# A change to a kernel

A Trainium2 kernel in raw Bass for eight cores. Each change is traced through the code before it is run; then its result is given, and at the end why.

## The inputs

From the reference program:

~~~python
kernel_name = 'mk_macaron_d2_jaxref_1024_4e0655'
~~~

The reference program's inputs, by name, type and shape, before any split over the cores:

~~~text
L0_attn_x: float32 [8, 4096, 1024]
L0_attn_c_attn_w: float32 [3072, 1024]
L0_attn_c_attn_b: float32 [3072]
L0_attn_c_proj_w: float32 [1024, 1024]
L0_attn_c_proj_b: float32 [1024]
L0_ffn_W1: float32 [4096, 1024]
L0_ffn_b1: float32 [4096]
L0_ffn_W2: float32 [1024, 4096]
L0_ffn_b2: float32 [1024]
L0_ffn_scale: float32 []
L1_attn_W_in: float32 [1024, 4232]
L1_attn_conv_w: float32 [2176, 16]
L1_attn_conv_b: float32 [2176]
L1_attn_dt_bias: float32 [8]
L1_attn_A_log: float32 [8]
L1_attn_D: float32 [8]
L1_attn_init_states: float32 [8, 256, 64]
L1_attn_norm_w: float32 [2048]
L1_attn_W_out: float32 [2048, 1024]
L1_attn_W_nl: float32 [1024, 1024]
L1_attn_b_nl: float32 [1024]
L1_ffn_w_freq_real: float32 [1024, 1024]
L1_ffn_w_freq_imag: float32 [1024, 1024]
L1_ffn_bias: float32 [1024]
~~~

## The kernel

This version passes the check below. Parts that the changes do not touch are left out, as marked.

~~~python
from contextlib import ExitStack, contextmanager
import numpy as np
import ml_dtypes
import concourse.bass as bass
import concourse.mybir as mybir
from concourse.bass_utils import run_bass_kernel_spmd
F32 = mybir.dt.float32
BF16 = mybir.dt.bfloat16
AF = mybir.ActivationFunctionType
ALU = mybir.AluOpType
AX = mybir.AxisListType
BF = ml_dtypes.bfloat16
D = 1024
T = 4096
# ... lines 15 to 74 left out
    sh["dft_sign"] = _tile_pp(np.where(np.arange(D) <= 512, 1.0, -1.0))
# ... lines 76 to 92 left out
class Sig:
    def __init__(self, g, name, *dims, step=1):
        self.sem = g.nc.alloc_semaphore(name=name)
        g.sems.append(self.sem)
        self.dims = dims
        self.step = step
        self.inc = (self.sem, step)
        self.all = (self.sem, step * int(np.prod(dims)))
    def __call__(self, *idx):
        n = 0
        for i, d in zip(idx, self.dims):
            assert 0 <= i < d
            n = n * d + i
        return (self.sem, (n + 1) * self.step)
def dma_sig(g, name, *dims):
    return Sig(g, name, *dims, step=16)
class Globals:
    def __init__(self, nc, es):
        self.nc, self.es = nc, es
        self.dr, self.sb, self.ps = {}, {}, {}
        self.sems = []
    def retire(self):
# ... lines 115 to 120 stand in the diff
        self.dr[name] = self.nc.dram_tensor(name, list(shape), dt, kind="Internal").ap()
    def S(self, name, shape, dt=F32):
        self.sb[name] = self.es.enter_context(
            self.nc.sbuf_tensor("sb_" + name, list(shape), dt))
        return self.sb[name]
    @contextmanager
    def room(self):
        outer = self.es
        with ExitStack() as es:
            self.es = es
            yield
        self.es = outer
def memory(g):
    g.din("x0", [T, D])
    g.out_t = g.nc.dram_tensor("out", [T, D], F32, kind="ExternalOutput").ap()
# ... lines 136 to 147 left out
    for i in range(4):
        g.din(f"dft_w{i}", [1024, 1024])
    g.din("dft_f", [1024, 1024], BF16)
    g.din("dft_g", [1024, 1024], BF16)
    g.din("dft_sign", [128, 8])
# ... lines 153 to 163 left out
    g.din("bnl_bc", [128, 1024])
    g.dscr("xa_hbm", [T, D])
    g.dscr("xb_hbm", [T, D])
# ... lines 167 to 172 stand in the diff
    g.dscr("dt_hbm", [T, 8])
    g.S("consts", [128, 8])
    g.S("idb", [128, 128], BF16)
# ... lines 176 to 181 stand in the diff
    nc, sb = g.nc, g.sb
    ones = Sig(g, "in_ones", 1)
    cvals = [1e-5, -0.5, 0.5, -1.0, 2.0, 1.0, 30.0, 0.0]
    for i, v in enumerate(cvals):
        nc.const_aps.register(F32, v, sb["consts"][:, i:i + 1])
    with nc.Block() as block:
        @block.gpsimd
        def _(h):
            for i, v in enumerate(cvals):
                h.memset(sb["consts"][:, i:i + 1], v)
            h.memset(sb["onesb"][:, :], 1.0)
            h.memset(sb["idb"][:, :], 1.0)
            h.memset(sb["idf"][:, :], 1.0)
            h.memset(sb["maskb"][:, :], 0.0).then_inc(*ones.inc)
            h.wait_ge(*ones(0))
            for n in ("idb", "idf"):
                h.affine_select(sb[n][:, :], sb[n][:, :], pattern=[[1, 128]],
                                compare_op=ALU.is_equal, fill=0.0, base=0, channel_multiplier=-1)
            h.affine_select(sb["maskb"][:, :], sb["maskb"][:, :], pattern=[[-1, 128]],
                            compare_op=ALU.is_ge, fill=-1e30, base=0, channel_multiplier=1)
class RowNorm:
    def __init__(self, g, tag, nt, src=None, slots=2, rs=None, tile=None, ready=None):
        self.g, self.src, self.slots = g, src, slots
        if src is not None:
            self.xin = g.S(tag + "_xin", [128, slots * 1024])
            self.loaded = [dma_sig(g, tag + f"_x_load{i}", (nt + slots - 1 - i) // slots)
                           for i in range(slots)]
        self.x_of = tile or self.slot
        self.ready = ready or (lambda t: self.loaded[t % self.slots](t // self.slots))
        self.xn = g.S(tag + "_xn", [128, 2 * 1024], BF16)
        self.st = g.S(tag + "_st", [128, 4 * 12])
        self.mv = g.S(tag + "_mv", [128, 4 * 2])
        self.rs_slots = 4 if rs is None else nt
        self.rs = g.S(tag + "_rs", [128, 4 * 2]) if rs is None else rs
        self.stats_done = Sig(g, tag + "_stats", nt, 3)
        self.rooted = Sig(g, tag + "_rooted", nt, 3)
        self.normed = Sig(g, tag + "_normed", nt)
        self.turned = Sig(g, tag + "_turned", nt)
        self.copied = Sig(g, tag + "_copied", nt)
# ... lines 221 to 226 left out
    def load(self, h, t):
        if t >= self.slots:
            h.wait_ge(*self.normed(t - self.slots))
        h.dma_start(out=self.x_of(t), in_=self.src[t * 128:(t + 1) * 128, :]
                    ).then_inc(*self.loaded[t % self.slots].inc)
# ... lines 232 to 240 left out
    def root(self, h, t):
# ... lines 242 to 250 left out
        h.tensor_scalar(nm, mv[:, 0:1], -1.0, rs, op0=ALU.mult,
                        op1=ALU.mult).then_inc(*self.rooted.inc)
    def normal(self, h, t):
        s = (t % 2) * 1024
        rs, nm = self.rs_of(t)
        h.wait_ge(*self.rooted(t, 2))
        if t >= 2:
            h.wait_ge(*self.turned(t - 2))
        h.activation(out=self.xn[:, s:s + 1024], in_=self.x_of(t), func=AF.Identity,
                     scale=rs, bias=nm).then_inc(*self.normed.inc)
    def turn(self, h, t, bank, banks=2):
# ... lines 262 to 264 left out
        if t >= banks:
            h.wait_ge(*self.copied(t - banks))
        for c in range(8):
            tr = h.transpose(pt[:, c * 128:(c + 1) * 128],
                             self.xn[:, s + c * 128:s + (c + 1) * 128], self.g.sb["idb"][:, :])
        tr.then_inc(*self.turned.inc)
# ... lines 271 to 279 stand in the diff
        self.ln = RowNorm(g, tag + "_ln", 32, src=src)
        self.xr = g.S(tag + "_xr", [128, 2 * 1024])
        self.erow = g.S(tag + "_erow", [128, 4 * 1024], BF16)
# ... lines 283 to 285 left out
        self.stage = [self.xr[:, 0:1024], self.xr[:, 1024:2048],
                      self.xlt[1][:, 0:2048].bitcast(F32), self.xlt[1][:, 2048:4096].bitcast(F32)]
# ... lines 288 to 298 left out
        self.h_mm = Sig(g, tag + "_h_mm", 8, 32)
# ... lines 300 to 316 left out
    def gpsimd(self, h):
        for t in range(4):
            self.ln.root(h, t)
        for b in range(8):
# ... lines 321 to 325 left out
                h.tensor_scalar_mul(self.b2, self.b2, 0.5).then_inc(*self.b2_half.inc)
                h.wait_ge(*self.b2_half(0))
            for t in range(b * 4, b * 4 + 4):
# ... lines 329 to 334 stand in the diff
            if n >= 8:
                h.wait_ge(*self.folded(n - 4))
            to, sig, _ = self.place(n)
            h.dma_start(out=to, in_=self.chunk(n)).then_inc(*sig.inc)
# ... lines 339 to 342 left out
        ln.load(h, 0)
        ln.load(h, 1)
# ... lines 345 to 352 left out
        ln.load(h, 2)
        ln.load(h, 3)
# ... lines 355 to 381 left out
        for i in range(2):
            h.wait_ge(*self.r_out[i].all)
    def tensor(self, h):
        ps, ln = self.g.ps, self.ln
        for t in range(4):
            ln.turn(h, t, 6 + t % 2)
        for b in range(8):
            xl = self.xlt[b % 2]
            h.wait_ge(*ln.copied(b * 4 + 3))
            for ht in range(32):
# ... lines 392 to 402 left out
                mm.then_inc(*self.h_mm.inc)
# ... lines 404 to 436 left out
    def scalar(self, h):
        ps, ln = self.g.ps, self.ln
# ... lines 439 to 443 left out
        for b in range(8):
            if b > 0:
                h.wait_ge(*self.o_mm(b - 1, 3, 1))
            for ht in range(32):
                h.wait_ge(*self.h_mm(b, ht))
# ... lines 449 to 454 left out
    def vector(self, h):
        ps, ln = self.g.ps, self.ln
        def copy(t):
            b, i = t // 4, t % 4
            h.wait_ge(*ln.turned(t))
            h.tensor_copy(self.xlt[b % 2][:, :].rearrange("p (c w) -> p c w", c=8)
                          [:, :, i * 128:(i + 1) * 128],
                          ln.copy_in(t, 6 + t % 2)).then_inc(*ln.copied.inc)
# ... lines 463 to 466 left out
        h.wait_ge(*ln.copied(0))
# ... lines 468 to 474 left out
        for n in range(32):
            i, k = n // 8, n % 8
            at, sig, c = self.place(n)
            h.wait_ge(*sig(c))
            h.scalar_tensor_tensor(
                self.w1[:, k * 4096 + i * 1024:k * 4096 + i * 1024 + 1024],
                self.erow[:, i * 1024:(i + 1) * 1024], self.oc[:, k * 8 + i:k * 8 + i + 1],
                at, op0=ALU.mult, op1=ALU.add).then_inc(*self.folded.inc)
        h.wait_ge(*self.e_in[1](0))
        for n in range(32):
            j, c = n // 8, n % 8
            at, sig, k = self.place(32 + n)
            h.wait_ge(*sig(k))
# ... lines 488 to 514 left out
    def run(self):
        with self.g.nc.Block() as block:
            @block.sync
            def _(h):
                self.sync(h)
            @block.gpsimd
            def _(h):
                self.gpsimd(h)
            @block.tensor
            def _(h):
                self.tensor(h)
            @block.scalar
            def _(h):
                self.scalar(h)
            @block.vector
            def _(h):
                self.vector(h)
def phase_qkv(g, kt, src):
    nc, sb, dr, ps = g.nc, g.sb, g.dr, g.ps
# ... lines 534 to 536 left out
    ln = RowNorm(g, "qkv_ln", 32, src=src)
    xlt = [g.S(f"qkv_xlt{i}", [128, 8 * 512], BF16) for i in range(2)]
# ... lines 539 to 560 left out
    with nc.Block() as block:
        @block.gpsimd
        def _(h):
# ... lines 564 to 596 left out
        def _(h):
# ... lines 598 to 630 left out
            for i in range(2):
                h.wait_ge(*q_out[i].all)
                h.wait_ge(*v_out[i].all)
        @block.tensor
        def _(h):
# ... lines 636 to 660 left out
            for b in range(8):
                xl = xlt[b % 2]
                h.wait_ge(*ln.copied(b * 4 + 3))
# ... lines 664 to 690 left out
        def _(h):
            def copy(t):
                h.wait_ge(*ln.turned(t))
                h.activation(out=xlt[t // 4 % 2][:, :].rearrange("p (c w) -> p c w", c=8)
                             [:, :, t % 4 * 128:t % 4 * 128 + 128],
                             in_=ln.copy_in(t, 6 + t % 2),
                             func=AF.Identity).then_inc(*ln.copied.inc)
# ... lines 698 to 702 left out
            for m in range(8):
                for half in range(2):
                    n = m * 2 + half
                    h.wait_ge(*f_mm(m, half))
                    h.activation(out=wv[:, m * 1024 + half * 512:m * 1024 + half * 512 + 512],
                                 in_=ps[n % 4][:, :], func=AF.Identity).then_inc(*f_act.inc)
            for b in range(8):
# ... lines 710 to 712 left out
                for i in range(4):
# ... lines 714 to 716 left out
                    for half in range(2):
                        h.wait_ge(*v_mm(t, half))
                        h.activation(out=vst[:, (t % 2) * 1024 + half * 512:
                                             (t % 2) * 1024 + half * 512 + 512],
                                     in_=ps[4 + half][:, :],
                                     func=AF.Identity).then_inc(*v_act.inc)
# ... lines 723 to 727 left out
        def _(h):
# ... lines 729 to 736 left out
            for half in range(2):
                h.wait_ge(*b_mm(half))
                h.scalar_tensor_tensor(g.attn_b[:, half * 512:half * 512 + 512], ps[4 + half][:, :],
                                       1.0 / 32.0, g.attn_b[:, half * 512:half * 512 + 512],
                                       op0=ALU.mult, op1=ALU.add).then_inc(*b_add.inc)
            for b in range(8):
                for i in range(4):
# ... lines 744 to 746 left out
                    for qk in range(2):
# ... lines 748 to 755 left out
                        for j, (src_ps, bias, cs_) in enumerate(
                                ((lo, blo, cos), (hi, bhi, sin), (hi, bhi, cos), (lo, blo, sin))):
                            h.scalar_tensor_tensor(tmp[qk * 4 + j][:, :], src_ps[:, :], bias, cs_,
                                                   op0=ALU.add, op1=ALU.mult).then_inc(*rot.inc)
                    if b < 7:
                        ln.stats(h, b * 4 + 4 + i)
def phase_softmax(g, kt, src, dst):
    nc, sb, dr, ps = g.nc, g.sb, g.dr, g.ps
    NT, N1 = 32, 16
    units = []
    for tq in range(NT):
        cut = 4 * ((tq + 8) // 8) if tq >= N1 else tq + 1
        units.append((tq, 0, cut))
        if cut < tq + 1:
            units.append((tq, cut, tq + 1))
    NU = len(units)
    banks, of_unit = [], []
    for u, (tq, k0, k1) in enumerate(units):
        of_unit.append([])
        for k in range(k0, k1, 4):
            of_unit[u].append(len(banks))
            banks.append((u, k, min(k1, k + 4)))
    NB = len(banks)
    last_of = {tq: u for u, (tq, _, _) in enumerate(units)}
# ... lines 780 to 782 left out
    q = g.S("sm_q", [128, 4 * 1024], BF16)
    p = g.S("sm_p", [128, 2 * 2048], BF16)
    pt = g.S("sm_pt", [128, 2 * 512], BF16)
# ... lines 786 to 791 stand in the diff
    def x_of(t):
        return xo[:, (t % 4) * 1024:(t % 4) * 1024 + 1024]
# ... lines 794 to 805 left out
    copied = Sig(g, "sm_copied", NB)
# ... lines 807 to 811 left out
    o_pre = Sig(g, "sm_o_pre", NT - N1)
    o_add = Sig(g, "sm_o_add", NT, 2)
# ... lines 814 to 819 stand in the diff
                            [:, i * 4:(i + 1) * 4, :]).then_inc(*v_in[i].inc)
# ... lines 821 to 829 stand in the diff
                    h.dma_start(out=q[:, (t % 4) * 1024:(t % 4) * 1024 + 1024],
                                in_=dr["q_hbm"][t]).then_inc(*q_in[t % 4].inc)
                    if t >= 4:
                        h.wait_ge(*x_out[t % 4](t // 4 - 1))
                    h.dma_start(out=x_of(t), in_=src[t * 128:(t + 1) * 128, :]
                                ).then_inc(*x_in[t % 4].inc)
                if t >= 2:
                    h.wait_ge(*o_add(t - 2, 1))
                    h.dma_start(out=dst[(t - 2) * 128:(t - 1) * 128, :], in_=x_of(t - 2)
# ... lines 839 to 844 stand in the diff
                tq, k0, k1 = units[u]
                if k0 == 0:
                    h.wait_ge(*q_in[tq % 4](tq // 4))
                for j, n in enumerate(of_unit[u]):
                    _, a, e = banks[n]
# ... lines 850 to 855 left out
                    for c in range(8):
                        mm = h.matmul(ps[j][:, 0:w],
                                      q[:, (tq % 4) * 1024 + c * 128:(tq % 4) * 1024 + c * 128 + 128],
                                      kt[:, c * T + a * 128:c * T + e * 128],
                                      start=(c == 0), stop=(c == 7 and not diag))
                    if diag:
                        mm = h.matmul(ps[j][:, w - 128:w], sb["idb"][:, :], sb["maskb"][:, :],
                                      start=False, stop=True)
                    mm.then_inc(*s_mm.inc)
            def turn(n):
# ... lines 866 to 869 left out
                if n >= 2:
                    h.wait_ge(*copied(n - 2))
                for k in range(e - a):
                    c0 = (u % 2) * 2048 + j * 512 + k * 128
# ... lines 874 to 876 left out
            def out(n):
                u, a, e = banks[n]
                h.wait_ge(*copied(n))
                h.wait_ge(*v_in[a // 4](0))
                for half in range(2):
# ... lines 882 to 886 left out
                    for k in range(a, e):
                        c0 = (n % 2) * 512 + (k - a) * 128
# ... lines 889 to 904 left out
        def _(h):
            for u in range(NU):
                tq = units[u][0]
                ns = of_unit[u]
                h.wait_ge(*um(u, 1))
                for j, n in enumerate(ns):
                    w = (banks[n][2] - banks[n][1]) * 128
                    c0 = (u % 2) * 2048 + j * 512
                    h.activation(out=p[:, c0:c0 + w], in_=ps[j][:, 0:w], func=AF.Exp,
                                 bias=col(u, NM), accum_out=col(u, BS + j)).then_inc(*ex.inc)
                if second(u):
                    h.activation(out=col(u, CR), in_=col(u - 1, UM), func=AF.Exp,
                                 bias=col(u, NM)).then_inc(*cr.inc)
                    for half in range(2):
                        if tq > N1:
                            h.wait_ge(*o_pre(tq - N1 - 1))
                        h.wait_ge(*o_mm(of_unit[u - 1][-1], half))
                        h.activation(out=o0[:, half * 512:half * 512 + 512], in_=ps[4 + half][:, :],
                                     func=AF.Identity).then_inc(*o_cp.inc)
        @block.vector
        def _(h):
# ... lines 926 to 940 left out
            def copy(n):
# ... lines 942 to 945 left out
                h.tensor_copy(pt[:, (n % 2) * 512:(n % 2) * 512 + w],
                              ps[6 + n % 2][:, :].bitcast(BF16)[:, 0:w]).then_inc(*copied.inc)
            def finish(u):
# ... lines 949 to 963 left out
                else:
                    d = tq - N1
                    h.wait_ge(*cr(d))
                    h.scalar_tensor_tensor(col(u, US), col(u - 1, US), col(u, CR), col(u, US),
                                           op0=ALU.mult, op1=ALU.add).then_inc(*fin2.inc)
# ... lines 969 to 973 left out
                    h.tensor_tensor(col(u, CS), col(u, CR), col(u, RS),
                                    op=ALU.mult).then_inc(*fin2.inc)
# ... lines 976 to 978 left out
                    h.scalar_tensor_tensor(x_of(tq), o0[:, :], col(u, CS), x_of(tq),
                                           op0=ALU.mult, op1=ALU.add).then_inc(*o_pre.inc)
                    h.wait_ge(*o_pre(d))
                for half in range(2):
                    h.wait_ge(*o_mm(ns[-1], half))
                    xh = x_of(tq)[:, half * 512:half * 512 + 512]
                    h.scalar_tensor_tensor(xh, ps[4 + half][:, :], col(u, RS), xh,
                                           op0=ALU.mult, op1=ALU.add).then_inc(*o_add.inc)
            maxes(0)
            for u in range(NU):
# ... lines 989 to 991 left out
                if u + 1 < NU:
                    maxes(u + 1)
# ... lines 994 to 1098 stand in the diff
    add = Sig(g, "sp_add", NT, 2)
    ln2 = RowNorm(g, "sp_ln2", NT, tile=ln.x_of, ready=lambda t: add(t, 1), rs=lnrs)
    hb = g.S("sp_hb", [128, 1024])
    xl1 = [g.S(f"sp_xl{i}", [128, 1024], BF16) for i in range(2)]
    wz = g.S("sp_wz", [128, 8 * 2048], BF16)
    wdt = g.S("sp_wdt", [128, 8 * 8], BF16)
    zst = g.S("sp_zst", [128, 2 * 2048], BF16)
    dtb = g.S("sp_dtb", [128, 8])
# ... lines 1107 to 1112 stand in the diff
    hbd = Sig(g, "sp_half_b", 1)
    xb = Sig(g, "sp_x_bias", NT)
    mm_ = Sig(g, "sp_mm", NT, 2)
# ... lines 1116 to 1122 left out
    with nc.Block() as block:
        @block.sync
        def _(h):
# ... lines 1126 to 1131 left out
            for t in range(2):
                ln.load(h, t)
            h.dma_start(out=hb[:, :], in_=dr["bsp_bc"]).then_inc(*small[0].inc)
# ... lines 1135 to 1140 stand in the diff
                    h.dma_start(out=dst[(t - 2) * 128:(t - 1) * 128, :], in_=ln.x_of(t - 2)
                                ).then_inc(*out[(t - 2) % NS].inc)
                if t + 4 < NT:
# ... lines 1144 to 1146 left out
                    ln.load(h, t + 4)
# ... lines 1148 to 1150 left out
                z_store(s)
            h.wait_ge(*dt_add(NT - 1))
            h.dma_start(out=dr["dt_hbm"].rearrange("(b m r) h -> m b r h", m=128, r=8),
# ... lines 1154 to 1159 stand in the diff
                h.wait_ge(*z_out[i].all)
        @block.gpsimd
        def _(h):
            def bias(t):
                h.wait_ge(*ln.normed(t))
                h.tensor_tensor(ln.x_of(t), ln.x_of(t), hb[:, :], op=ALU.add).then_inc(*xb.inc)
            for i in range(4):
                h.dma_start(out=wzv[:, :, i * 512:(i + 1) * 512],
                            in_=win[:, :, i * 512:(i + 1) * 512]).then_inc(*wl[i].inc)
            h.dma_start(out=wdt[:, :].rearrange("p (k w) -> p k w", k=8),
                        in_=win[:, :, 4224:4232]).then_inc(*wl[4].inc)
            ln.root(h, 0)
            ln.root(h, 1)
            h.wait_ge(*small[0](0))
            h.tensor_scalar_mul(hb[:, :], hb[:, :], 0.5).then_inc(*hbd.inc)
            h.wait_ge(*hbd(0))
            ln.root(h, 2)
            bias(0)
            h.dma_start(out=wbc[:, :].rearrange("p (k w) -> p k w", k=8),
                        in_=win[:, :, 4096:4224]).then_inc(*wl[5].inc)
            for i in range(2):
                h.dma_start(out=wx[i][:, :].rearrange("p (k w) -> p k w", k=8),
                            in_=win[:, :, 2048 + i * 512:2560 + i * 512]).then_inc(*wl[6 + i].inc)
            for t in range(NT):
                if t + 1 < NT:
                    bias(t + 1)
                ln2.root(h, t)
                if t + 3 < NT:
                    ln.root(h, t + 3)
            for i in range(5, 8):
                h.wait_ge(*wl[i](0))
        @block.tensor
        def _(h):
            def z(s):
# ... lines 1194 to 1208 left out
                    h.wait_ge(*dt_add(s - 1))
                for k in range(8):
                    mm = h.matmul(ps[5][:, 0:8],
# ... lines 1212 to 1218 stand in the diff
                if t < NT:
                    h.wait_ge(*ln.copied(t))
                    for half in range(2):
                        if t > 0:
                            h.wait_ge(*add(t - 1, half))
# ... lines 1224 to 1227 left out
                        mm.then_inc(*mm_.inc)
                if t > 0:
                    ln2.turn(h, t - 1, 7, 1)
                if t >= 8:
                    if t % 8 == 0:
                        h.wait_ge(*ln2.copied(t - 1))
# ... lines 1234 to 1237 left out
        def _(h):
            def copy(t):
                h.wait_ge(*ln.turned(t))
                if t >= 2:
                    h.wait_ge(*mm_(t - 2, 1))
                h.activation(out=xl1[t % 2][:, :], in_=ps[6][:, :].bitcast(BF16),
                             func=AF.Identity).then_inc(*ln.copied.inc)
            def silu(s):
                for q in range(4):
                    n = s * 4 + q
                    h.wait_ge(*z_mm(s, q))
                    if q == 0 and s >= 2:
                        h.wait_ge(*z_out[s % 2](s // 2 - 1))
# ... lines 1251 to 1259 stand in the diff
                if t + 2 < NT:
                    ln.normal(h, t + 2)
                if t >= 8:
                    silu(t - 8)
                ln2.normal(h, t)
            for s in range(NT - 8, NT):
                silu(s)
        @block.vector
        def _(h):
            def copy2(t):
                b, i = t // 8, t % 8
                h.wait_ge(*ln2.turned(t))
                h.tensor_copy(xlv[:, :, b, :, i * 16:i * 16 + 16],
                              ln2.copy_in(t, 7).rearrange("p k (m r) -> p k r m", r=8)
                              ).then_inc(*ln2.copied.inc)
            def dt(s):
# ... lines 1276 to 1278 left out
                h.tensor_tensor(dtp[:, s * 8:s * 8 + 8], ps[5][:, 0:8], dtb[:, :],
                                op=ALU.add).then_inc(*dt_add.inc)
            for t in range(3):
                ln.stats(h, t)
            for t in range(NT + 1):
                if t < NT:
                    h.wait_ge(*xb(t))
                    for half in range(2):
                        xh = ln.x_of(t)[:, half * 512:half * 512 + 512]
                        h.wait_ge(*mm_(t, half))
                        h.scalar_tensor_tensor(xh, ps[half][:, :], 0.5, xh,
                                               op0=ALU.mult, op1=ALU.add).then_inc(*add.inc)
# ... lines 1291 to 1299 left out
def phase_conv(g, xlt, wbc, wx, dtraw):
    nc, sb, dr, ps = g.nc, g.sb, g.dr, g.ps
# ... lines 1302 to 1336 left out
    with nc.Block() as block:
        @block.sync
        def _(h):
            h.dma_start(out=wk[:, :], in_=dr["convw_band"]).then_inc(*small[0].inc)
            h.dma_start(out=cb[:, :], in_=dr["convb_bc"]).then_inc(*small[1].inc)
            h.dma_start(out=dtraw[:, :].rearrange("p (c h) -> p c h", h=8),
                        in_=dr["dt_hbm"].rearrange("(c p) h -> p c h", p=128)
                        ).then_inc(*small[2].inc)
            for u, (i, b) in enumerate(units):
                h.wait_ge(*c_act(last_q(u)))
                w = 512 if parts[i] < 4 else 192
                c0 = parts[i] * 512
                h.dma_start(out=dr["xs_hbm"][b * 1024:(b + 1) * 1024, c0:c0 + w].rearrange(
                            "(m r) w -> m r w", r=8),
                            in_=stg[u % 2][:, 0:8 * w].rearrange("p (r w) -> p r w", r=8)
                            ).then_inc(*st_out[u % 2].inc)
            h.wait_ge(*small[2](0))
            for i in range(2):
                h.wait_ge(*st_out[i].all)
        @block.gpsimd
        def _(h):
            for u, (i, b) in enumerate(units):
                ng = wide(i) // 16
                xv = xg[u % 2][:, :].rearrange("p (g m) -> p g m", g=32)
                if u >= 2:
                    h.wait_ge(*c_mm(last_q(u - 2)))
                if b == 0:
                    h.memset(xv[:, 0:ng, 0:2], 0.0).then_inc(*hist.inc)
                else:
                    xo = xg[1 - u % 2][:, :].rearrange("p (g m) -> p g m", g=32)
                    h.wait_ge(*tr_cp(t_no[u - 1, ng // 8 - 1]))
                    h.tensor_copy(xv[:, 0:ng, 0:2], xo[:, 0:ng, 128:130]).then_inc(*hist.inc)
                if b == 3 and i in (1, 2):
                    h.wait_ge(*in_mm(u, 7))
                    h.dma_start(out=wv[i], in_=win[:, :, 2048 + (parts[i] + 2) * 512:
                                                   2560 + (parts[i] + 2) * 512]
                                ).then_inc(*wl[i - 1].inc)
        @block.tensor
        def _(h):
# ... lines 1376 to 1387 left out
            def turn(u, k):
# ... lines 1389 to 1395 left out
                for j in range(8):
                    c0 = (k * 8 + j) * 128
# ... lines 1398 to 1400 left out
            def conv(u, q):
# ... lines 1402 to 1410 left out
                for j in range(4):
                    gr = q * 4 + j
                    for s in range(3):
                        c0 = (gr * 3 + s) * 128
# ... lines 1415 to 1432 left out
        def _(h):
# ... lines 1434 to 1471 left out
        def _(h):
# ... lines 1473 to 1493 left out
            def bias(u, q):
# ... lines 1495 to 1499 left out
                c0 = parts[i] * 512 + q * 64
# ... lines 1501 to 1523 left out
def phase_ssd(g, src, dst, lnrs, dtraw):
    nc, sb, dr, ps = g.nc, g.sb, g.dr, g.ps
# ... lines 1526 to 1544 left out
    gm = g.S("sd_gm", [128, 128])
# ... lines 1546 to 1549 left out
    mm_ = g.S("sd_m", [128, 1024], BF16)
# ... lines 1551 to 1569 left out
    def part(base, j):
# ... lines 1571 to 1616 left out
    ln = RowNorm(g, "sd_ln", NC, tile=x_of, ready=lambda t: x_add(t, 1))
# ... lines 1618 to 1634 left out
    before = {u: freed[uses[i - 2][0]](*uses[i - 2][1:]) for i, u in enumerate(uses) if i >= 2}
# ... lines 1636 to 1638 left out
    with nc.Block() as block:
        @block.sync
        def _(h):
# ... lines 1642 to 1694 left out
        def _(h):
# ... lines 1696 to 1796 left out
        def _(h):
# ... lines 1798 to 1805 left out
            def turn_bc(n):
                x0 = (n % 3) * 2240 + 2048
# ... lines 1808 to 1867 left out
            def turn_g(n, k):
                pt = turn_round(("gt", n, k))
                h.wait_ge(*gate(n, 3))
                for c in range(8):
                    c0 = (n % 2) * 2048 + (k * 8 + c) * 128
# ... lines 1873 to 1887 left out
            def turn_t(n):
                pt = turn_round(("tt", n, 0))
                h.wait_ge(*t_done(n, 1))
                for c in range(8):
                    c0 = (n % 2) * 1024 + c * 128
# ... lines 1893 to 1895 left out
            def nonlin(n, half):
# ... lines 1897 to 1900 left out
                for c in range(8):
                    c0 = (n % 2) * 1024 + c * 128
# ... lines 1903 to 1906 left out
            def spectral(n, half):
# ... lines 1908 to 1911 left out
                for c in range(8):
                    c0 = (n % 2) * 1024 + c * 128
# ... lines 1914 to 1972 left out
        def _(h):
# ... lines 1974 to 1993 left out
            def turned(n, k):
# ... lines 1995 to 1997 left out
                c0 = (n % 2) * 2048 + k * 1024
# ... lines 1999 to 2031 left out
            for n in range(NI):
# ... lines 2033 to 2066 left out
                if n < 2:
                    for w in range(n * 8, n * 8 + 8):
                        h.wait_ge(*wo_in[w % NX](w // NX))
                        h.activation(out=wo[:, w * 1024:(w + 1) * 1024], in_=x_of(w),
                                     func=AF.Identity, scale=nw[:, w:w + 1]).then_inc(*wo_fold.inc)
        @block.vector
        def _(h):
# ... lines 2074 to 2083 left out
            def make_ce(n):
# ... lines 2085 to 2088 left out
                h.tensor_tensor(heads(ce, n % 2), heads(el),
                                ctd[:, :].unsqueeze(1).broadcast_to([128, 8, 128]),
                                op=ALU.mult).then_inc(*ce_done.inc)
# ... lines 2092 to 2102 left out
            def make_gm(n):
# ... lines 2104 to 2106 left out
                h.tensor_tensor(gm[:, :], ps[7][:, 0:128], tri[:, :],
                                op=ALU.mult).then_inc(*gm_done.inc)
            def gated(n, q):
# ... lines 2110 to 2115 left out
                c0 = (n % 2) * 2048 + q * 512
                h.tensor_tensor(gy[:, c0:c0 + 512], ps[bank_of["y", n, q]][:, :],
                                sz[:, c0:c0 + 512], op=ALU.mult).then_inc(*gate.inc)
# ... lines 2119 to 2128 left out
            def soft(n, j):
# ... lines 2130 to 2132 left out
                c0 = (n % 2) * 1024 + j * 512
                h.scalar_tensor_tensor(tk[:, c0:c0 + 512], ps[3 + 3 * j][:, :], rt[:, n:n + 1],
                                       ot[:, j * 512:(j + 1) * 512], op0=ALU.mult,
                                       op1=ALU.mult).then_inc(*t_done.inc)
# ... lines 2137 to 2142 left out
            def residual(k, half):
# ... lines 2144 to 2146 left out
                h.scalar_tensor_tensor(xh, ps[bank_of["nl", k, half]][:, :],
                                       lnrs[:, 2 * k + 1:2 * k + 2], xh, op0=ALU.add,
                                       op1=ALU.add).then_inc(*x_add.inc)
            def last(k, half):
# ... lines 2151 to 2153 left out
                h.scalar_tensor_tensor(xh, ps[bank_of["f", k, half]][:, :], 0.5, xh, op0=ALU.mult,
                                       op1=ALU.add).then_inc(*f_add.inc)
            def split(base, v, rest, first):
                w = v.rearrange("p (c h) -> p c h", h=8)
                r = rest.rearrange("p (c h) -> p c h", h=8)
                h.tensor_copy(part(base, 0), w).then_inc(*pro_v.inc)
                h.wait_ge(*pro_v(first))
                h.tensor_tensor(r, w, part(base, 0), op=ALU.subtract).then_inc(*pro_v.inc)
                h.wait_ge(*pro_v(first + 1))
                h.tensor_copy(part(base, 1), r).then_inc(*pro_v.inc)
                h.wait_ge(*pro_v(first + 2))
                h.tensor_tensor(r, r, part(base, 1), op=ALU.subtract).then_inc(*pro_v.inc)
                h.wait_ge(*pro_v(first + 3))
                h.tensor_copy(part(base, 2), r).then_inc(*pro_v.inc)
# ... lines 2168 to 2170 left out
            h.scalar_tensor_tensor(scr[2], dtraw[:, :], 0.0, scr[1], op0=ALU.max,
                                   op1=ALU.add).then_inc(*pro_v.inc)
            h.wait_ge(*pro_v(1))
            h.scalar_tensor_tensor(scr[3].rearrange("p (c h) -> p c h", h=8),
                                   scr[2].rearrange("p (c h) -> p c h", h=8), -1.0,
                                   ea.unsqueeze(1).broadcast_to([128, 32, 8]), op0=ALU.mult,
                                   op1=ALU.mult).then_inc(*pro_v.inc)
# ... lines 2178 to 2182 left out
            h.tensor_tensor(scr2[1], scr[0], scr2[0], op=ALU.subtract).then_inc(*pro_v.inc)
# ... lines 2184 to 2187 left out
            h.tensor_tensor(wv[:, :], scr2[1], ps[1][:, 0:256], op=ALU.add).then_inc(*pro_v.inc)
# ... lines 2189 to 2228 left out
def build_program():
    nc = bass.Bass("TRN2", target_bir_lowering=False, dynamic_dma_scratch_size=16384)
    with ExitStack() as es:
        g = Globals(nc, es)
        memory(g)
        phase_init(g)
# ... lines 2235 to 2241 stand in the diff
            g.S("attn_b", [128, 1024])
            g.attn_b = g.sb["attn_b"]
            with g.room():
                phase_qkv(g, kt, xa)
                g.retire()
# ... lines 2247 to 2274 stand in the diff
    nc = build_program()
    in_maps = []
    for i in range(8):
        m = dict(sh)
        m.update(per_core[i])
        in_maps.append(m)
# ... lines 2281 to 2283 left out
~~~

## The check

Each version is built for the chip and then run in the instruction-level simulator with its race detector on. The run must end, and the outputs must be finite and agree with the reference within bounds. A version can fail by a data race, a semaphore race, a deadlock, NaN or inf, wrong values, a read of memory that it has not written, or a refusal by the build. The simulator fills memory that was never written with NaN and refuses most reads of bytes that still belong to an earlier tile.

## Change 1, to the kernel above

~~~diff
--- before.py
+++ after.py
@@ -115,6 +115,12 @@
         self.nc.clear_and_free_semaphores(self.sems)
         self.sems = []
         self.nc.all_engine_barrier()
+    def keep(self, sig):
+        self.sems.remove(sig.sem)
+        return sig
+    def last_use(self, sig):
+        self.sems.append(sig.sem)
+        return sig
     def din(self, name, shape, dt=F32):
         self.dr[name] = self.nc.dram_tensor(name, list(shape), dt, kind="ExternalInput").ap()
     def dscr(self, name, shape, dt=F32):
@@ -167,6 +173,7 @@
     g.dscr("eo_hbm", [16, 1024], BF16)
     g.dscr("q_hbm", [32, 128, 1024], BF16)
     g.dscr("v_hbm", [T, D], BF16)
+    g.dscr("x1_hbm", [1024, 1024], BF16)
     g.dscr("m_hbm", [1024, 1024], BF16)
     g.dscr("sz_hbm", [T, 2048], BF16)
     g.dscr("xs_hbm", [T, 2240], BF16)
@@ -176,6 +183,8 @@
     g.S("idf", [128, 128])
     g.S("onesb", [128, 128], BF16)
     g.S("maskb", [128, 128], BF16)
+    g.S("mamba_rs", [128, 64])
+    g.S("mamba_dt", [128, 256])
     for i in range(8):
         g.ps[i] = g.es.enter_context(g.nc.psum_tensor(f"p{i}", [128, 512], F32))
 def phase_init(g):
@@ -271,9 +280,9 @@
     def copy_in(self, t, bank):
         return self.g.ps[bank][:, :].bitcast(BF16).rearrange("p (c w) -> p c w", c=8)
 class Ffn0:
-    def __init__(self, g, tag, src, dst):
-        self.g, self.src, self.dst = g, src, dst
-        self.w1 = g.S(tag + "_w1", [128, 8 * 4096], BF16)
+    def __init__(self, g, tag, src, dst, w1, late=None):
+        self.g, self.src, self.dst, self.late = g, src, dst, late
+        self.w1 = w1
         self.w2 = g.S(tag + "_w2", [128, 32 * 1024], BF16)
         self.ht = g.S(tag + "_ht", [128, 32 * 512], BF16)
         self.xlt = [g.S(tag + f"_xlt{i}", [128, 8 * 512], BF16) for i in range(2)]
@@ -329,6 +338,9 @@
                 xr = self.xr[:, (t % 2) * 1024:(t % 2) * 1024 + 1024]
                 h.wait_ge(*self.r_in[t % 2](t // 2))
                 h.tensor_tensor(xr, xr, self.b2, op=ALU.add).then_inc(*self.r_bias.inc)
+                if t == 29 and self.late:
+                    h.wait_ge(*self.h_mm(7, 31))
+                    self.late(h, self.w1)
     def sync(self, h):
         dr, ln = self.g.dr, self.ln
         def weights(n):
@@ -786,6 +798,15 @@
     xo = g.S("sm_x", [128, 4 * 1024])
     o0 = g.S("sm_o0", [128, 1024])
     st = g.S("sm_st", [128, 4 * 32])
+    fw = g.S("sm_fold_w", [128, 4 * 1024])
+    fx = g.S("sm_fold_x", [128, 2 * 1024], BF16)
+    fs = g.S("sm_fold_sign", [128, 8])
+    fs_in = dma_sig(g, "sm_fold_sign_load", 1)
+    fw_in = [dma_sig(g, f"sm_fold_load{i}", 8) for i in range(4)]
+    fold = Sig(g, "sm_fold", 8, 4)
+    flip = Sig(g, "sm_fold_flip", 2)
+    fx_out = [dma_sig(g, f"sm_fold_store{i}", 4) for i in range(2)]
+    fold_at = {10 + 2 * k: k for k in range(8)}
     BM, UM, NM, BS, US, CR, RS, CS = 0, 4, 5, 8, 12, 13, 14, 15
     def col(u, k, n=1):
         return st[:, (u % 4) * 32 + k:(u % 4) * 32 + k + n]
@@ -814,6 +835,27 @@
     with nc.Block() as block:
         @block.gpsimd
         def _(h):
+            def weight_fold(k):
+                a = [fw[:, i * 1024:(i + 1) * 1024] for i in range(4)]
+                x1 = fx[:, (k % 2) * 1024:(k % 2) * 1024 + 1024]
+                for i in range(4):
+                    h.wait_ge(*fw_in[i](k))
+                if k == 4:
+                    h.wait_ge(*fs_in(0))
+                    for i in (1, 3):
+                        h.tensor_scalar(a[i], a[i], fs[:, 4:5], None,
+                                        op0=ALU.mult).then_inc(*flip.inc)
+                    h.wait_ge(*flip(1))
+                op = ALU.add if k <= 4 else ALU.subtract
+                h.tensor_tensor(a[1], a[0], a[1], op=op).then_inc(*fold.inc)
+                h.tensor_tensor(a[3], a[2], a[3], op=op).then_inc(*fold.inc)
+                h.wait_ge(*fold(k, 1))
+                if k >= 2:
+                    h.wait_ge(*fx_out[k % 2](k // 2 - 1))
+                h.tensor_tensor(x1[:, 0:513], a[1][:, 0:513], a[3][:, 0:513],
+                                op=ALU.add).then_inc(*fold.inc)
+                h.tensor_tensor(x1[:, 513:1024], a[1][:, 513:1024], a[3][:, 513:1024],
+                                op=ALU.subtract).then_inc(*fold.inc)
             for i in range(8):
                 h.dma_start(out=v[:, i * 4096:(i + 1) * 4096].rearrange("p (t d) -> p t d", t=4),
                             in_=dr["v_hbm"].rearrange("(t p) d -> p t d", p=128)
@@ -821,9 +863,24 @@
             for t in range(NT):
                 h.wait_ge(*x_in[t % 4](t // 4))
                 h.tensor_tensor(x_of(t), x_of(t), g.attn_b[:, :], op=ALU.add).then_inc(*x_b.inc)
+                if t in fold_at:
+                    weight_fold(fold_at[t])
         @block.sync
         def _(h):
+            h.dma_start(out=fs[:, :], in_=dr["dft_sign"]).then_inc(*fs_in.inc)
             for t in range(NT + 2):
+                if t - 1 in fold_at:
+                    k = fold_at[t - 1]
+                    h.wait_ge(*fold(k, 3))
+                    h.dma_start(out=dr["x1_hbm"][k * 128:(k + 1) * 128, :],
+                                in_=fx[:, (k % 2) * 1024:(k % 2) * 1024 + 1024]
+                                ).then_inc(*fx_out[k % 2].inc)
+                if t + 1 in fold_at:
+                    k = fold_at[t + 1]
+                    for i in range(4):
+                        h.dma_start(out=fw[:, i * 1024:(i + 1) * 1024],
+                                    in_=dr[f"dft_w{i}"][k * 128:(k + 1) * 128, :]
+                                    ).then_inc(*fw_in[i].inc)
                 if t < NT:
                     if t >= 4:
                         h.wait_ge(*s_mm(of_unit[last_of[t - 4]][-1]))
@@ -839,6 +896,8 @@
                                 ).then_inc(*x_out[(t - 2) % 4].inc)
             for i in range(4):
                 h.wait_ge(*x_out[i].all)
+            for i in range(2):
+                h.wait_ge(*fx_out[i].all)
         @block.tensor
         def _(h):
             def scores(u):
@@ -994,105 +1053,13 @@
                 for n in ns[2:]:
                     copy(n)
                 finish(u)
-def phase_dft(g, mm_):
-    nc, dr, ps = g.nc, g.dr, g.ps
-    x1 = g.S("dft_x1", [128, 8 * 1024], BF16)
-    fm = g.S("dft_fm", [128, 8 * 1024], BF16)
-    gm = g.S("dft_gm", [128, 8 * 1024], BF16)
-    ut = g.S("dft_ut", [128, 8 * 1024], BF16)
-    part = [g.S(f"dft_part{i}", [128, 2 * 1024]) for i in range(4)]
-    sg = g.S("dft_sign", [128, 8])
-    sgl = dma_sig(g, "dft_sign_load", 1)
-    tabs = [dma_sig(g, f"dft_table_load{i}", 1) for i in range(2)]
-    pl = [[dma_sig(g, f"dft_part_load{i}_{s}", 4) for s in range(2)] for i in range(4)]
-    fold = Sig(g, "dft_fold", 8, 4)
-    u_mm = Sig(g, "dft_u_mm", 8, 2)
-    u_cp = Sig(g, "dft_u_copy", 8, 2)
-    m_mm = Sig(g, "dft_m_mm", 8, 2)
-    m_cp = Sig(g, "dft_m_copy", 8, 2)
-    ms = dma_sig(g, "dft_m_store", 1)
-    with nc.Block() as block:
-        @block.sync
-        def _(h):
-            h.dma_start(out=sg[:, :], in_=dr["dft_sign"]).then_inc(*sgl.inc)
-            for k in range(8):
-                for i in range(4):
-                    if k >= 2:
-                        h.wait_ge(*fold(k - 2, 3))
-                    h.dma_start(out=part[i][:, (k % 2) * 1024:(k % 2) * 1024 + 1024],
-                                in_=dr[f"dft_w{i}"][k * 128:(k + 1) * 128, :]
-                                ).then_inc(*pl[i][k % 2].inc)
-            h.wait_ge(*m_cp(7, 1))
-            h.dma_start(out=dr["m_hbm"].rearrange("(k p) n -> p k n", p=128),
-                        in_=mm_[:, :].rearrange("p (k n) -> p k n", k=8)).then_inc(*ms.inc)
-            h.wait_ge(*ms(0))
-        @block.gpsimd
-        def _(h):
-            for i, (t, n) in enumerate(((fm, "dft_f"), (gm, "dft_g"))):
-                h.dma_start(out=t[:, :].rearrange("p (k n) -> p k n", k=8),
-                            in_=dr[n].rearrange("(k p) n -> p k n", p=128)).then_inc(*tabs[i].inc)
-        @block.vector
-        def _(h):
-            h.wait_ge(*sgl(0))
-            for k in range(8):
-                s = (k % 2) * 1024
-                a = [p[:, s:s + 1024] for p in part]
-                for i in range(4):
-                    h.wait_ge(*pl[i][k % 2](k // 2))
-                h.scalar_tensor_tensor(a[1], a[1], sg[:, k:k + 1], a[0], op0=ALU.mult,
-                                       op1=ALU.add).then_inc(*fold.inc)
-                h.scalar_tensor_tensor(a[3], a[3], sg[:, k:k + 1], a[2], op0=ALU.mult,
-                                       op1=ALU.add).then_inc(*fold.inc)
-                h.wait_ge(*fold(k, 1))
-                h.tensor_tensor(x1[:, k * 1024:k * 1024 + 513], a[1][:, 0:513], a[3][:, 0:513],
-                                op=ALU.add).then_inc(*fold.inc)
-                h.tensor_tensor(x1[:, k * 1024 + 513:(k + 1) * 1024], a[1][:, 513:1024],
-                                a[3][:, 513:1024], op=ALU.subtract).then_inc(*fold.inc)
-        @block.tensor
-        def _(h):
-            h.wait_ge(*tabs[0](0))
-            for k in range(8):
-                h.wait_ge(*fold(k, 3))
-            for m in range(8):
-                for half in range(2):
-                    n = m * 2 + half
-                    if n >= 4:
-                        h.wait_ge(*u_cp((n - 4) // 2, n % 2))
-                    for k in range(8):
-                        mm = h.matmul(ps[n % 4][:, :],
-                                      x1[:, k * 1024 + m * 128:k * 1024 + m * 128 + 128],
-                                      fm[:, k * 1024 + half * 512:k * 1024 + half * 512 + 512],
-                                      start=(k == 0), stop=(k == 7))
-                    mm.then_inc(*u_mm.inc)
-            h.wait_ge(*tabs[1](0))
-            for m in range(8):
-                for half in range(2):
-                    n = m * 2 + half
-                    if n >= 4:
-                        h.wait_ge(*m_cp((n - 4) // 2, n % 2))
-                    for k in range(8):
-                        if n == 0:
-                            h.wait_ge(*u_cp(k, 1))
-                        mm = h.matmul(ps[4 + n % 4][:, :],
-                                      ut[:, k * 1024 + m * 128:k * 1024 + m * 128 + 128],
-                                      gm[:, k * 1024 + half * 512:k * 1024 + half * 512 + 512],
-                                      start=(k == 0), stop=(k == 7))
-                    mm.then_inc(*m_mm.inc)
-        @block.scalar
-        def _(h):
-            for m in range(8):
-                for half in range(2):
-                    h.wait_ge(*u_mm(m, half))
-                    c0 = m * 1024 + half * 512
-                    h.activation(out=ut[:, c0:c0 + 512], in_=ps[(m * 2 + half) % 4][:, :],
-                                 func=AF.Identity).then_inc(*u_cp.inc)
-            for m in range(8):
-                for half in range(2):
-                    h.wait_ge(*m_mm(m, half))
-                    c0 = m * 1024 + half * 512
-                    h.activation(out=mm_[:, c0:c0 + 512], in_=ps[4 + (m * 2 + half) % 4][:, :],
-                                 func=AF.Identity).then_inc(*m_cp.inc)
-def phase_spectral(g, m, src, dst, xlt, lnrs, wbc, wx):
+def load_tables(g, late):
+    def load(h, to):
+        for i, n in enumerate(("x1_hbm", "dft_f", "dft_g")):
+            h.dma_start(out=to[:, i * 8192:(i + 1) * 8192].rearrange("p (k n) -> p k n", k=8),
+                        in_=g.dr[n].rearrange("(k p) n -> p k n", p=128)).then_inc(*late[i].inc)
+    return load
+def phase_spectral(g, m, src, dst, xlt, lnrs, wbc, wx, tabs):
     nc, sb, dr, ps = g.nc, g.sb, g.dr, g.ps
     NT, NS = 32, 6
     ln = RowNorm(g, "sp_ln", NT, src=src, slots=NS)
@@ -1107,6 +1074,12 @@
     dtp = g.S("sp_dtp", [128, 256])
     wzv = wz[:, :].rearrange("p (k w) -> p k w", k=8)
     win = dr["w_in"].rearrange("(k p) w -> p k w", p=128)
+    x1, fm, gm, ut = [xlt[:, i * 8192:(i + 1) * 8192] for i in range(4)]
+    u_mm = Sig(g, "sp_u_mm", 8, 2)
+    u_cp = Sig(g, "sp_u_copy", 8, 2)
+    m_mm = Sig(g, "sp_m_mm", 8, 2)
+    m_cp = Sig(g, "sp_m_copy", 8, 2)
+    ms = dma_sig(g, "sp_m_store", 1)
     xlv = xlt[:, :].rearrange("p (k b r m) -> p k b r m", k=8, b=4, r=8)
     small = [dma_sig(g, f"sp_small{i}", 1) for i in range(2)]
     wl = [dma_sig(g, f"sp_w_load{i}", 1) for i in range(8)]
@@ -1135,6 +1108,9 @@
             h.dma_start(out=dtb[:, :], in_=dr["dtb_bc"]).then_inc(*small[1].inc)
             for t in range(2, 4):
                 ln.load(h, t)
+            h.wait_ge(*m_cp(7, 1))
+            h.dma_start(out=dr["m_hbm"].rearrange("(k p) n -> p k n", p=128),
+                        in_=m[:, :].rearrange("p (k n) -> p k n", k=8)).then_inc(*ms.inc)
             for t in range(NT + 2):
                 if t >= 2:
                     h.wait_ge(*add(t - 2, 1))
@@ -1154,6 +1130,7 @@
                         in_=dtp[:, :].rearrange("p (b r h) -> p b r h", b=4, r=8)
                         ).then_inc(*dt_out.inc)
             h.wait_ge(*dt_out(0))
+            h.wait_ge(*ms(0))
             for i in range(NS):
                 h.wait_ge(*out[i].all)
             for i in range(2):
@@ -1212,7 +1189,34 @@
                                   xlv[:, k, b, r, :],
                                   wdt[:, k * 8:k * 8 + 8], start=(k == 0), stop=(k == 7))
                 mm.then_inc(*dt_mm.inc)
+            def half_of_table(w, k, half):
+                return w[:, k * 1024 + half * 512:k * 1024 + half * 512 + 512]
+            h.wait_ge(*tabs[0](0))
+            h.wait_ge(*tabs[1](0))
+            for n in range(16):
+                i, half = n // 2, n % 2
+                if n >= 4:
+                    h.wait_ge(*u_cp((n - 4) // 2, half))
+                for k in range(8):
+                    mm = h.matmul(ps[n % 4][:, :], x1[:, k * 1024 + i * 128:k * 1024 + i * 128 + 128],
+                                  half_of_table(fm, k, half), start=(k == 0), stop=(k == 7))
+                mm.then_inc(*u_mm.inc)
             ln.turn(h, 0, 6, 1)
+            h.wait_ge(*tabs[2](0))
+            for n in range(16):
+                i, half = n // 2, n % 2
+                if n == 2:
+                    h.wait_ge(*ln.copied(0))
+                if n >= 4:
+                    h.wait_ge(*m_cp((n - 4) // 2, half))
+                for k in range(8):
+                    if n == 0:
+                        h.wait_ge(*u_cp(k, 1))
+                    mm = h.matmul(ps[4 + n % 4][:, :],
+                                  ut[:, k * 1024 + i * 128:k * 1024 + i * 128 + 128],
+                                  half_of_table(gm, k, half), start=(k == 0), stop=(k == 7))
+                mm.then_inc(*m_mm.inc)
+            h.wait_ge(*m_cp(7, 1))
             for t in range(NT + 1):
                 if t + 1 < NT:
                     ln.turn(h, t + 1, 6, 1)
@@ -1251,9 +1255,18 @@
                     c0 = (s % 2) * 2048 + q * 512
                     h.activation(out=zst[:, c0:c0 + 512], in_=ps[2 + n % 3][:, :],
                                  func=AF.Silu).then_inc(*z_act.inc)
-            ln.normal(h, 0)
+            for n in range(16):
+                h.wait_ge(*u_mm(n // 2, n % 2))
+                h.activation(out=ut[:, n * 512:n * 512 + 512], in_=ps[n % 4][:, :],
+                             func=AF.Identity).then_inc(*u_cp.inc)
+                if n == 11:
+                    ln.normal(h, 0)
             copy(0)
             ln.normal(h, 1)
+            for n in range(16):
+                h.wait_ge(*m_mm(n // 2, n % 2))
+                h.activation(out=m[:, n * 512:n * 512 + 512], in_=ps[4 + n % 4][:, :],
+                             func=AF.Identity).then_inc(*m_cp.inc)
             for t in range(NT):
                 if t + 1 < NT:
                     copy(t + 1)
@@ -2235,7 +2248,7 @@
         g.retire()
         x0, xa, xb = g.dr["x0"], g.dr["xa_hbm"], g.dr["xb_hbm"]
         with g.room():
-            Ffn0(g, "f0a", x0, xa).run()
+            Ffn0(g, "f0a", x0, xa, g.S("f0a_w1", [128, 8 * 4096], BF16)).run()
             g.retire()
         with g.room():
             kt = g.S("kt", [128, 8 * T], BF16)
@@ -2247,28 +2260,25 @@
             with g.room():
                 phase_softmax(g, kt, xa, xb)
                 g.retire()
+        tabs = [g.keep(dma_sig(g, f"table_load{i}", 1)) for i in range(3)]
+        lnrs, dtraw = g.sb["mamba_rs"], g.sb["mamba_dt"]
         with g.room():
-            Ffn0(g, "f0b", xb, xa).run()
-            g.retire()
+            xlt = g.S("mamba_xlt", [128, 8 * T], BF16)
+            with g.room():
+                Ffn0(g, "f0b", xb, xa, xlt, load_tables(g, tabs)).run()
+                g.retire()
+            wbc = g.S("mamba_wbc", [128, 8 * 128], BF16)
+            wx = [g.S(f"mamba_wx{i}", [128, 8 * 512], BF16) for i in range(2)]
+            with g.room():
+                m = g.S("spectral_m", [128, 8 * 1024], BF16)
+                tabs = [g.last_use(t) for t in tabs]
+                phase_spectral(g, m, xa, xb, xlt, lnrs, wbc, wx, tabs)
+                g.retire()
+            with g.room():
+                phase_conv(g, xlt, wbc, wx, dtraw)
+                g.retire()
         with g.room():
-            lnrs = g.S("mamba_rs", [128, 64])
-            dtraw = g.S("mamba_dt", [128, 256])
-            with g.room():
-                xlt = g.S("mamba_xlt", [128, 8 * T], BF16)
-                wbc = g.S("mamba_wbc", [128, 8 * 128], BF16)
-                wx = [g.S(f"mamba_wx{i}", [128, 8 * 512], BF16) for i in range(2)]
-                with g.room():
-                    m = g.S("spectral_m", [128, 8 * 1024], BF16)
-                    with g.room():
-                        phase_dft(g, m)
-                        g.retire()
-                    phase_spectral(g, m, xa, xb, xlt, lnrs, wbc, wx)
-                    g.retire()
-                with g.room():
-                    phase_conv(g, xlt, wbc, wx, dtraw)
-                    g.retire()
-            with g.room():
-                phase_ssd(g, xb, g.out_t, lnrs, dtraw)
+            phase_ssd(g, xb, g.out_t, lnrs, dtraw)
     return nc
 def kernel(**inputs):
     sh, per_core = host_prep(inputs)
~~~

### Trace

1. Hunks in order.
- `keep` and `last_use` move a semaphore out of and into `g.sems`.
- New DRAM `x1_hbm`; `mamba_rs` (256 B) and `mamba_dt` (1024 B) become persistent.
- `Ffn0` takes `w1` and `late`; its gpsimd loop calls `late` at t = 29.
- Softmax gains `fw`, `fx`, `fs`, five semaphore groups, a gpsimd `weight_fold` and sync loads and stores.
- `phase_dft` goes; `load_tables` arrives.
- Spectral gains u and m products in banks 0-3 and 4-7, with operands held in quarters of `xlt`, plus an m store.
- `build_program` re-nests rooms.

2. Does `keep` leave a semaphore cleared too early or never? `dma_sig` appends three semaphores to `g.sems` and `keep` removes them, so the retire after `Ffn0` f0b leaves them alone. `last_use` re-adds them before `phase_spectral`, whose retire clears them. Each receives 16 once, and the tensor engine waits for 16 on all three before that retire. Closed.

3. Space in `Ffn0`, per partition: w1 65536, w2 65536, ht 32768, two xlt 16384, ln xin 8192, xn 4096, st/mv/rs 256, xr 8192, erow 8192, making 209152. Persistent: consts 32, idb 256, idf 512, onesb 256, maskb 256, then mamba 1280, making 2592. Total 211744. The usable size is 224 KiB less 16 KiB of scratch, about 208 KiB, so about 1,100 B remain for lines 283-285. Those lines are left out. `oc` is indexed up to 7*8+7, about 256 B. `b2` as a separate 4096 B tile would already have overflowed the passing version (210464 + 4096), so it must be a view. Nothing printed exceeds the limit, though the margin is small.

4. Space in softmax: kt 64 KiB, attn_b 4, v 64, q 8, p 8, pt 2, xo 16, o0 4, st 0.5, new fw 16 and fx 4, plus about 2.6 of persistent tiles: about 193 KiB. This fits with room for small unseen tiles.

5. `late`: it overwrites `w1` while f0b may still read it? It waits `h_mm(7, 31)`, value 256, the last hidden-layer group. MATMULs complete in order, so all reads of `w1` have ended. The vector writes to it (`folded`) precede those matmuls.
Can the wait deadlock? At t = 29 in b = 7 gpsimd has yet to add biases 30 and 31. Reaching h_mm(7,31) needs `ln.copied(31)` and the o outputs of block 6, whose rows are at most 27. The root calls for later rows are in left-out lines 321-325; the four-row prologue shows roots running at least four rows ahead, which puts root(31) no later than t = 27. No cycle is visible.

6. The loads are read only after f0b's block. Their destination is `mamba_xlt`, allocated in the outer room, so the inner room's exit does not free it. wbc and wx take the freed inner bytes, not these. Source `x1_hbm` was completed in softmax by `fx_out[i].all`. Tensor waits tabs[0] and tabs[1] before u and tabs[2] before m, as the Trainium skill requires for DMA data: the full 16 on a semaphore of its own. Closed.

7. `fold_at` is {10:0, 12:1, ..., 24:7}. Sync at t = 9 loads fw for k = 0. At t = 11 it waits fold(0,3) = 4, stores fx slot 0, then loads k = 1 over fw. Middle, t = 17: waits fold(3,3) = 16, stores slot 1, loads k = 4. Last load at t = 23 (k = 7); last store at t = 25. Every reload follows the fold that read the old bytes.
Slot reuse in fx: k = 2 waits `fx_out[0](0)` = 16, the store of k = 0. k = 7 waits `fx_out[1](2)` = 48, the store of k = 5. Each store semaphore ends at 64 and `.all` is 64. `fw_in[i](k)` ends at 128 with eight loads, and load k+1 cannot be issued before fold k finishes, so no two loads mix on it.

8. Cycle between sync and gpsimd? Gpsimd at t = 10 needs x_in for row 10, issued by sync at t = 10, before sync's t = 11 wait. The fold itself needs fw_in issued at t = 9. At k = 2, t = 14, fx_out[0](0) comes from sync t = 11. Sync t = 12 waits o_add(10,1), which needs x_b(10), issued before the fold. No loop.

9. Hazards between consecutive Pool instructions. The skill warns that Pool program order does not order cores across partitions; here every instruction uses the same 128 partitions, and the dependent pairs also wait: flip(1) = 2 before the adds, fold(k,1) before the x1 writes. Arithmetic: `dft_sign` column k is +1 for rows up to 512. So k = 0-3 add, k = 5-7 subtract, and k = 4 (row 512 positive, the others negative) flips by `fs[:, 4:5]` then adds. This equals the removed `a1*sign + a0`. All operands are in SBUF, so gpsimd may read them; the bf16 output matches the old rounding.

10. Layout: `x1_hbm[k*128+p, n]` loads to `[p, k*1024+n]`, the old x1 layout. The four slices of 8192 columns fill 32768 = 8*T, exactly the tile.

11. Spectral tensor u loop: n = 0-3 into banks 0-3; n = 4 waits u_cp(0,0), n = 15 waits u_cp(5,1), the eleventh-earlier count 12, which frees bank 3. Counted directly, n - 4 = 11 gives value 12: correct. Scalar copies n to `ut` at n*512, matching m*1024+half*512.
After copy n = 11 scalar does `ln.normal(h, 0)`, needing roots from gpsimd and stats from vector, with rows loaded by sync before its m_cp wait. None of these wait on u.

12. Bank 6 is shared by `ln.turn(h, 0, 6, 1)` and m at n = 2. Tensor waits `ln.copied(0)` there, and scalar's `copy(0)` precedes its m copies; copy(0) needs only turned(0). m at n = 0 waits u_cp(k,1) up to k = 7, so all `ut` is written. n = 4 waits m_cp(0,0) for bank 4. Then `h.wait_ge(*m_cp(7, 1))` = 16 covers both m as operand and the reuse of banks 0-7 in the row loop, whose turn(1) rewrites bank 6.

13. Vector `copy2` overwrites `xlv`, the same bytes as x1, fm, gm and ut. It waits `ln2.turned`, and `ln2.turn` is issued after tensor's m_cp(7,1) wait, so every table read has ended. Gpsimd `bias(0)` waits normed(0), still supplied. Sync stores m after m_cp(7,1) and waits `ms(0)` before the room closes; the loads of rows 0-3 sit earlier, so vector's first three stats do not starve.

14. Moved names: `lnrs` is written through `ln2` before ssd; `dtraw` is filled by conv's DMA; both now outlive every room. The waits removed with `phase_dft` have replacements for tables, fold, u, m and the store.

15. Forecast: the riskiest new access is the table load over `w1`, later read and overwritten as `xlt`; `h_mm(7, 31)`, the tabs waits and m_cp(7,1) close it. The only doubt left is the margin of about 1,100 B with unseen lines. A pass is expected.

Verdict before the run: it passes the check (chance of passing: 84 in 100).

### Result

The version passed the check. It also gave the right result on a Trainium2 chip.

## Why change 1 passed

A near version read memory that it had not written, or went out of bounds:

~~~text
RuntimeError: Attempt to read data for sbuf tensor sb_mamba_xlt (id: 79) accessed memory that's potentially conflicting with
  - sb_f0b_w1 (line 129, 
~~~

From that version to this one:

~~~diff
--- before.py
+++ after.py
@@ -281,7 +281,7 @@
         return self.g.ps[bank][:, :].bitcast(BF16).rearrange("p (c w) -> p c w", c=8)
 class Ffn0:
-    def __init__(self, g, tag, src, dst, late=None):
+    def __init__(self, g, tag, src, dst, w1, late=None):
         self.g, self.src, self.dst, self.late = g, src, dst, late
-        self.w1 = g.S(tag + "_w1", [128, 8 * 4096], BF16)
+        self.w1 = w1
         self.w2 = g.S(tag + "_w2", [128, 32 * 1024], BF16)
         self.ht = g.S(tag + "_ht", [128, 32 * 512], BF16)
@@ -2249,5 +2249,5 @@
         x0, xa, xb = g.dr["x0"], g.dr["xa_hbm"], g.dr["xb_hbm"]
         with g.room():
-            Ffn0(g, "f0a", x0, xa).run()
+            Ffn0(g, "f0a", x0, xa, g.S("f0a_w1", [128, 8 * 4096], BF16)).run()
             g.retire()
         with g.room():
@@ -2262,10 +2262,10 @@
                 g.retire()
         tabs = [g.keep(dma_sig(g, f"table_load{i}", 1)) for i in range(3)]
-        with g.room():
-            Ffn0(g, "f0b", xb, xa, late=load_tables(g, tabs)).run()
-            g.retire()
         lnrs, dtraw = g.sb["mamba_rs"], g.sb["mamba_dt"]
         with g.room():
             xlt = g.S("mamba_xlt", [128, 8 * T], BF16)
+            with g.room():
+                Ffn0(g, "f0b", xb, xa, xlt, load_tables(g, tabs)).run()
+                g.retire()
             wbc = g.S("mamba_wbc", [128, 8 * 128], BF16)
             wx = [g.S(f"mamba_wx{i}", [128, 8 * 512], BF16) for i in range(2)]
~~~

The fragile place is the early table load. Near the end of `Ffn0` f0b, `self.late(h, self.w1)` sends DMAs into the tile that held the first weights, and `phase_spectral` reads them from `xlt` after f0b has retired. In the passing version these are one allocation: `xlt = g.S("mamba_xlt", ...)` stands in the outer room and goes in as `Ffn0(g, "f0b", xb, xa, xlt, load_tables(g, tabs))`, so closing f0b's inner room does not free the bytes.

In the near version `Ffn0` allocated its own `f0b_w1`, the room closed, and `mamba_xlt` was allocated afterwards. The data was written under the old name and read under the new one. The message says so: a read of `sb_mamba_xlt` is "potentially conflicting with" `sb_f0b_w1`. The cut message does not name the reading instruction; it is likely the u product's `x1` or `fm` operand, the first printed tensor reads of that tile. The rule comes from the message and the stated check: most reads of bytes that still belong to an earlier tile are refused.

Within the shared tile, `h.wait_ge(*self.h_mm(7, 31))` orders the load after the old weights' last matmul reads, the `tabs` waits order the table reads after the load, and `m_cp(7, 1)` precedes the overwrite by `copy2`.

The trace in hindsight. The forecast was right. Step 6 decided it: the DMAs write `mamba_xlt` in the outer room, the same allocation that `phase_spectral` reads, which is the point the near version failed on. Step 11 is false where it says "the eleventh-earlier count 12, which frees bank 3": at n = 15 the wait is `u_cp(5, 1)`, count 12, which is copy n = 11, four earlier; bank 3 is right. Recounts hold for 209152, 2592 and 211744 bytes, `h_mm(7, 31)` = 256 and `fx_out[1](2)` = 48. Steps 3, 4 and 5 leaned on left-out lines: the rest of the f0b tiles, the softmax tile `v` and the root schedule. The result settles those doubts: the build found space and nothing hung.

To carry over. When a load is issued in one phase and used in a later one, check that the destination is the same allocation, in a room that outlives both, and that its old readers are waited for before the load.
